# A change to a kernel

A Trainium2 kernel in raw Bass. Each change is traced through the code before it is run; then its result is given, and at the end why.

## The inputs

From the reference program:

~~~python
kernel_name = 'mk_adj_resnorm_d4_adj_r2_af9d91'
~~~

The reference program's inputs, by name, type and shape:

~~~text
x: float32 [64, 128, 128]
adj: float32 [64, 128, 128]
L0_gnn_W_rel: float32 [128, 128]
L0_gnn_b_rel: float32 [128]
L0_gnn_W_root: float32 [128, 128]
L0_gnn_ln_gamma: float32 [128]
L0_gnn_ln_beta: float32 [128]
L1_gnn_w_se: float32 [3, 128]
L1_gnn_b_se: float32 [3]
L1_gnn_conv1_w: float32 [128, 128, 1]
L1_gnn_bn1_g: float32 [128]
L1_gnn_bn1_b: float32 [128]
L1_gnn_bn1_m: float32 [128]
L1_gnn_bn1_v: float32 [128]
L1_gnn_conv2_w: float32 [128, 128, 17]
L1_gnn_bn2_g: float32 [128]
L1_gnn_bn2_b: float32 [128]
L1_gnn_bn2_m: float32 [128]
L1_gnn_bn2_v: float32 [128]
L1_gnn_w_msg: float32 [128, 128]
L1_gnn_b_msg: float32 [128]
L1_gnn_w_ih: float32 [384, 256]
L1_gnn_b_ih: float32 [384]
L1_gnn_w_hh: float32 [384, 128]
L1_gnn_b_hh: float32 [384]
L2_gnn_W0: float32 [256, 128]
L2_gnn_b0: float32 [256]
L2_gnn_W1: float32 [128, 256]
L2_gnn_b1: float32 [128]
L3_gnn_eps: float32 [1]
L3_gnn_W1: float32 [128, 256]
L3_gnn_b1: float32 [256]
L3_gnn_W2: float32 [256, 128]
L3_gnn_b2: float32 [128]
~~~

## The kernel

This version passes the check below. Parts that the changes do not touch are left out, as marked.

~~~python
from contextlib import ExitStack
import numpy as np
import concourse.bass as bass
from concourse import mybir
F32 = mybir.dt.float32
U32 = mybir.dt.uint32
ALU = mybir.AluOpType
ACT = mybir.ActivationFunctionType
X = mybir.AxisListType.X
B, N, D = 64, 128, 128
LEAF = 16
# ... lines 12 to 28 stand in the diff
        out[f"cut{s}"] = c == (r // s) * s + s // 2 - 1 + (r % s >= s // 2)
    for s in range(7):
        h = 1 << s
        out[f"upper{s}"] = (r // (2 * h) == c // (2 * h)) & (r % (2 * h) < h) & (c % (2 * h) >= h)
    return np.stack([out[n] for n in PLANES], 1).astype(np.float32)
def leaf_consts():
    i = np.arange(LEAF)
    eye = np.eye(LEAF, dtype=np.float32)
    row = np.concatenate([i, i - 100, eye.ravel(), eye[::-1].ravel()]).astype(np.float32)
    return np.broadcast_to(row, (128, row.size)).copy()
class Steps:
# ... lines 40 to 46 left out
    def go(self, ins):
        self.n += 1
        ins.then_inc(self.sem, 1)
        return self.n
    def after(self, count):
        self.eng.wait_ge(self.sem, count)
    def rewind(self):
        self.eng.sem_clear(self.sem)
        self.n = 0
def graph_net(nc, args, outs):
    ctx = ExitStack()
    with ctx:
        def sb(name, shape, dt=F32):
            return ctx.enter_context(nc.sbuf_tensor(name, shape, dt))
        def sem(name):
# ... lines 62 to 68 stand in the diff
        rows_dram = scratch("rows_dram", (B * len(ROWS) * N,))
        x2_dram = scratch("x2_dram", (B, N, D))
        vt_dram = scratch("vt_dram", (B, N, N))
        plane = sb("plane", [N, len(PLANES), N])
        big_a = sb("big_a", [128, N * N])
        big_b = sb("big_b", [128, N * N])
        small = sb("small", [128, 64])
        psum = ctx.enter_context(nc.psum_tensor("psum", [128, 8, 512], F32))
        pl = {n: plane[:, i, :] for i, n in enumerate(PLANES)}
        ident = pl["ident"]
        def over(ap, count, axis=1):
            ap = ap.unsqueeze(axis)
            shape = list(ap.shape)
            shape[axis] = count
            return ap.broadcast_to(shape)
        adj_g = big_b[0:B, :].rearrange("g (i j) -> g i j", i=N)
# ... lines 85 to 100 stand in the diff
        leafc = sb("leafc", [128, 2 * LEAF + 2 * LEAF * LEAF])
        lane_at = 0
        def lane(*shape):
            nonlocal lane_at
            size = int(np.prod(shape))
            flat = big_b[:, lane_at:lane_at + size]
# ... lines 107 to 115 left out
        l_s = lane(64, LQ)
        l_rot = lane(4, LQ, 2, LEAF)
# ... lines 118 to 123 stand in the diff
        g_ds = sb("g_ds", [B, N])
        g_zs = sb("g_zs", [B, N])
        g_on = sb("g_on", [B, N])
        g_rank = sb("g_rank", [B, N])
# ... lines 128 to 135 left out
        vloop = sem("vector_loop_step")
        root_wanted = sem("root_wanted")
        root_ready = sem("root_ready")
        tri_ready = sem("tri_ready")
        tri_stored = sem("tri_stored")
# ... lines 141 to 146 left out
        def S(name):
            if name not in all_sem:
                all_sem[name] = sem(name)
            return all_sem[name]
        block = ctx.enter_context(nc.Block())
        A = args
        g1 = lambda i: gs[:, i:i + 1]
        def v_laplacian(v, st):
# ... lines 155 to 157 left out
            v.tensor_copy(disq[:, :], deg[:, :]).then_inc(root_wanted, 1)
            v.wait_ge(root_ready, 1)
            st(v.reciprocal(disq[:, :], disq[:, :]))
            diag = big_b[0:B, ::N + 1]
            st(v.tensor_tensor(diag, diag, deg[:, :], ALU.subtract))
            st(v.tensor_tensor(adj_g, adj_g, over(disq[:, :], N, 2), ALU.mult))
            st(v.tensor_tensor(adj_g, adj_g, over(disq[:, :], N, 1), ALU.mult))
            st(v.tensor_tensor(lap_g, adj_g, adj_g.rearrange("g i j -> g j i"), ALU.add))
# ... lines 166 to 259 stand in the diff
            st(v.tensor_scalar(g1(20), g1(20), 1e-30, None, ALU.max))
            st(v.reciprocal(g1(21), g1(20)))
            st(v.tensor_scalar(tri[:, :, :], tri[:, :, :], g1(21), None, ALU.mult))
            st(v.scalar_tensor_tensor(gvec[:, 0, :], tri[:, 1, :], -1.0, tri[:, 1, :], ALU.mult, ALU.max))
            cut = gvec[:, 0, LEAF - 1:N - 1:LEAF]
# ... lines 265 to 267 left out
            v.sem_inc(tri_ready, 1)
        def v_leaves(v, st, lp):
# ... lines 270 to 277 left out
            per = lambda ap: over(ap, LEAF, 2)
# ... lines 279 to 311 left out
            GAM, Y, R, P, R_INV, P_INV = range(6)
# ... lines 313 to 325 left out
            with v.Fori(0, SWEEPS) as sw:
# ... lines 327 to 350 left out
                lp(v.tensor_reduce(at3, t3, X, ALU.add))
                dl = at3[:, 0, :]
                v.tensor_copy(t1, at3[:, 1, :]).then_inc(root_wanted, 1)
                lp(v.tensor_tensor(t16(4)[:, :, 1:LEAF], oh[:, :, 0:LEAF - 1], d16[:, :, 1:LEAF], ALU.mult))
# ... lines 355 to 361 stand in the diff
                lp(v.tensor_tensor(t0, t0, t1, ALU.add))
                lp(v.scalar_tensor_tensor(el, t0, 0.5, t4, ALU.mult, ALU.mult))
# ... lines 364 to 375 left out
                v.tensor_copy(rt2[:, 1, :], rt_).then_inc(root_wanted, 1)
                lp.go(v.tensor_tensor(sm, dl, dl1, ALU.add))
                lp(v.tensor_tensor(df, df, fl2, ALU.mult))
                for out, x in ((sg1, sm), (sg2, df), (t5, g)):
                    n_sign = lp.go(v.tensor_scalar(out, x, 0.0, 2.0, ALU.is_ge, ALU.mult))
                lp.after(n_sign)
                lp.go(v.tensor_tensor(bbm, rows(i16), per(m), ALU.is_lt))
# ... lines 383 to 389 stand in the diff
                lp.go(v.tensor_tensor(q_, q_, rt2[:, 0, :], ALU.add))
# ... lines 391 to 402 left out
                for i in reversed(range(L1)):
                    j = i + 1
                    n_r = lp.go(v.scalar_tensor_tensor(pair(R, j), over(pstate, 2, 2), 1e-36, b_or_0[:, :, :, i], ALU.max, ALU.add))
                    n_d = lp.go(v.scalar_tensor_tensor(prod_d, pstate, 1e-36, dsig[:, :, i], ALU.max, ALU.mult))
# ... lines 407 to 411 left out
                    n_p = lp.go(v.tensor_tensor(pstate, hist(GAM, i), hist(Y, i), ALU.mult))
# ... lines 413 to 418 left out
                v.wait_ge(S("rotated"), sw + 1)
                v.tensor_copy(l_cs[:, :], l_seq[:, 2:4]).then_inc(root_wanted, 1)
# ... lines 421 to 448 left out
                v.tensor_copy(t2, t1).then_inc(root_wanted, 1)
# ... lines 450 to 480 left out
                lp.go(v.copy_predicated(b16[:, :, up], kw.bitcast(U32)[:, :, dn], ebit[:, :, up]))
# ... lines 482 to 488 stand in the diff
                lp(v.tensor_tensor(t5, t0, t1, ALU.mult))
# ... lines 490 to 521 left out
            v.wait_ge(S("rotated"), SWEEPS + 1)
            v.sem_inc(leaves_ready, 1)
        def p_rotate(p, lp):
            p.sem_inc(S("rotated"), 1)
            with p.Fori(0, SWEEPS) as sw:
                p.wait_ge(S("rotations_ready"), sw + 1)
# ... lines 528 to 539 left out
        GS = tuple(WIDE // s for s in LEVELS)
        NSOLVE = tuple(B // g for g in GS)
        SOLVES = tuple(sum(NSOLVE[:i]) for i in range(len(LEVELS)))
# ... lines 543 to 553 left out
        col = {n: cols[:, i, :] for i, n in enumerate(col_names)}
        def v_level_rows(v, st, lp, lev):
# ... lines 556 to 571 left out
            zb, db = blocks(g_z[:, :]), blocks(g_d[:, :])
# ... lines 573 to 581 left out
            live, key = gvec[:, 1, :], gvec[:, 2, :]
# ... lines 583 to 606 left out
                    st(v.tensor_copy(slot_i[part], pl["iota"][part, cols_i]))
                else:
                    st(v.tensor_copy(slot_i[part].rearrange("g (b i) -> g b i", i=il), over(pl["iota"][part, 0:il], nbl, 1)))
# ... lines 610 to 638 left out
            R = {n: blocks(g_rows[:, i, :]) for i, n in enumerate(ROWS)}
# ... lines 640 to 649 left out
            st.go(v.tensor_scalar(apart, pl["iota"][0:B, :], 1000.0, 1000.0, ALU.mult, ALU.add))
# ... lines 651 to 655 left out
            wide = nb == 2
# ... lines 657 to 661 left out
            if wide:
                for b in range(nb):
                    half = slice(b * B, (b + 1) * B)
# ... lines 665 to 669 left out
            dd_, t_, r_, rt, h_, x_, m_ = (c(i) for i in range(7))
            for k in range(1, blk):
                at = lambda ap: ap[:, :, k]
                bf = lambda ap: ap[:, :, k - 1]
                q0, zk = bf(r_q), at(r_zk2)
                n_t = lp.go(v.tensor_tensor(t_, q0, zk, ALU.add))
                n_d = lp.go(v.tensor_tensor(dd_, at(r_far), bf(r_far), ALU.subtract))
                if nb < 4:
                    lp.after(n_t)
                    n_h = lp.go(v.scalar_tensor_tensor(h_, t_, r_tol2, t_, ALU.mult, ALU.mult))
# ... lines 680 to 683 left out
                    n_x = lp.go(v.scalar_tensor_tensor(x_, q0, rt, dd_, ALU.mult, ALU.mult))
# ... lines 685 to 688 left out
                else:
                    n_r = lp.go(v.tensor_tensor(r_, q0, zk, ALU.mult))
                    lp.after(n_t)
                    n_h = lp.go(v.tensor_tensor(h_, t_, t_, ALU.mult))
# ... lines 693 to 696 left out
                    n_h = lp.go(v.tensor_tensor(h_, h_, r_tol2, ALU.mult))
                    lp.after(n_i)
                    n_x = lp.go(v.tensor_tensor(x_, rt, dd_, ALU.mult))
# ... lines 700 to 709 left out
            if wide:
                for b in range(nb):
                    half = slice(b * B, (b + 1) * B)
# ... lines 713 to 723 left out
            zp, tau, cc, ss, skp, nrm, w0_, w1_ = (sc(i) for i in range(9, 17))
            st(v.memset(fl(10), 1.0))
            st(v.tensor_tensor(cur(tau), bef(pq), cur(zk2), ALU.add))
            st(v.tensor_copy(fl(9), fl(1)))
            st(v.tensor_scalar(sc_w[:, 9:11, :], sc_w[:, 9:11, :], 1e-30, None, ALU.max))
            st(v.tensor_copy(sc_w[:, 11:13, :], sc_w[:, 9:11, :]))
            v.sem_inc(root_wanted, 1)
            v.wait_ge(root_ready, N + SWEEPS * 4 + lev + SOLVES[lev] * (ROOT_ITERS + 1) + 1)
            st(v.reciprocal(sc_w[:, 13:15, :], sc_w[:, 11:13, :]))
            st(v.tensor_tensor(sc_w[:, 13:15, :], sc_w[:, 13:15, :], sc_w[:, 9:11, :], ALU.mult))
            st(v.tensor_tensor(sc_w[:, 9:11, :], sc_w[:, 11:13, :], sc_w[:, 13:15, :], ALU.add))
            st(v.tensor_scalar(sc_w[:, 9:11, :], sc_w[:, 9:11, :], 2.0 ** -21, None, ALU.mult))
            st(v.tensor_scalar(fl(7), fl(3), 0.0, 2.0, ALU.is_ge, ALU.mult))
# ... lines 737 to 761 left out
            p_row, w_row = g_rows[:, ROWS.index("pole"), :], g_rows[:, ROWS.index("weight"), :]
# ... lines 763 to 771 left out
        def v_level_merge(v, st, lp, lev):
# ... lines 773 to 782 left out
            allg = lambda ap: over(ap, gs_, 1)
            perp = lambda ap: over(ap, blk, 2)
            q = lambda i: ms[:, i, 0:gs_]
            (gap, last, wsum, wn, right, org, wc, sgm, eta, fe, dfe, y0, dy, cc, aa, qq, num, den, t0, t1, on,
             own_w, own_d, offv, le, wd, qx) = (q(i) for i in range(27))
            diag_c, super_c = pl[f"diag{blk}"][:, 0:blk], pl[f"super{blk}"][:, 0:blk]
            nroot = N + SWEEPS * 4 + lev + 1 + SOLVES[lev] * (ROOT_ITERS + 1)
            with v.Fori(0, nsolve) as i:
                cb = lambda n: col[n][:, bass.ds(i * gs_, gs_)]
                loaded = 16 * sum(NSOLVE[x] * (N // LEVELS[x]) for x in range(lev)) + 16 * nb
                v.wait_ge(S("scan_rows_in"), i * (16 * nb) + loaded)
# ... lines 794 to 844 left out
                with v.Fori(0, ROOT_ITERS) as it:
# ... lines 846 to 850 left out
                    n_y = lp.go(v.tensor_tensor(dy, gap, y0, ALU.subtract))
                    n_c = lp.go(v.scalar_tensor_tensor(cc, fe, 1.0, sgm, ALU.add, ALU.mult))
                    lp.after(n_y)
                    n_b = lp.go(v.tensor_tensor(t0, dfe, dy, ALU.mult))
# ... lines 855 to 865 left out
                    v.tensor_copy(qq, qx).then_inc(root_wanted, 1)
                    lp(v.tensor_scalar(le, aa, 0.0, None, ALU.is_le))
                    v.wait_ge(root_ready, i * (ROOT_ITERS + 1) + it + (nroot + 1))
# ... lines 869 to 939 left out
                    lp(p.tensor_tensor(perm, over(pl["iota"], GB, 1), over(rank_c[:, :], N, 2), ALU.subtract))
# ... lines 941 to 950 left out
        flat = lambda t: t.rearrange("p g n -> p (g n)")
# ... lines 952 to 972 left out
        at = 0
# ... lines 974 to 1064 left out
                def root(k):
                    a.wait_ge(S("ln_wanted"), i * 3 + k)
                    a.activation(ln_s[:, 2, :], ln_s[:, 2, :], ACT.Sqrt).then_inc(S("ln_ready"), 1)
# ... lines 1068 to 1090 left out
        def transposes(t, bank, src, ready, parts=N):
# ... lines 1092 to 1167 left out
                v.tensor_tensor(vhT, vhT, over(pl["above"], FB, 1), ALU.mult).then_inc(S("vhT_ready"), 1)
# ... lines 1169 to 1197 left out
        def a_tail(a):
            with a.Fori(0, NF) as i:
                def root(k):
                    a.wait_ge(S("ln_wanted"), i * 2 + (3 * NF + k))
                    a.activation(ln_s[:, 2, :], ln_s[:, 2, :], ACT.Sqrt).then_inc(S("ln_ready"), 1)
# ... lines 1203 to 1213 left out
                a.copy(flat(c2t), psum[:, 1, :]).then_inc(S("c2_ready"), 1)
                a.wait_ge(S("vf_ps"), i + 1)
                a.copy(flat(vf), psum[:, 3, :]).then_inc(S("vf_ready"), 1)
                a.wait_ge(S("aggT_ps"), i + 1)
                a.copy(flat(aggT), psum[:, 4, :]).then_inc(S("aggT_ready"), 1)
                a.wait_ge(S("hid_ps"), i + 1)
                a.activation(flat(hT0), psum[:, 5, :], ACT.Relu, bias=par[:, 8:9]).then_inc(S("hid_ready"), 1)
                a.activation(flat(hT1), psum[:, 6, :], ACT.Relu, bias=par[:, 9:10]).then_inc(S("hid_ready"), 1)
                root(3)
                a.wait_ge(S("h3_ps"), i + 1)
                a.copy(flat(hT3), psum[:, 1, :]).then_inc(S("h3_ready"), 1)
                a.wait_ge(S("hid3_ps"), i + 1)
                a.activation(flat(hT0), psum[:, 2, :], ACT.Relu, bias=par[:, 10:11]).then_inc(S("hid3_ready"), 1)
                a.activation(flat(hT1), psum[:, 3, :], ACT.Relu, bias=par[:, 11:12]).then_inc(S("hid3_ready"), 1)
                root(4)
        def t_tail(t):
            with t.Fori(0, NF) as i:
# ... lines 1231 to 1275 left out
                t.matmul(psum[:, 6, :], w0T[:, D:2 * D], flat(aggT), start=True, stop=True).then_inc(S("hid_ps"), 1)
# ... lines 1277 to 1293 left out
                t.matmul(psum[:, 3, :], w3a[:, D:2 * D], flat(hT3), start=True, stop=True).then_inc(S("hid3_ps"), 1)
                t.wait_ge(S("hid3_ready"), i * 2 + 2)
                for g in range(FB):
                    t.matmul(pg(4, g), hT0[:, g, :], w3b[:, 0:D], start=True, stop=False)
                    t.matmul(pg(4, g), hT1[:, g, :], w3b[:, D:2 * D], start=False, stop=False)
# ... lines 1299 to 1304 stand in the diff
            v_front(v, st, lp)
            v.wait_ge(S("x2_stored"), 16 * NF + 16)
# ... lines 1307 to 1313 left out
            for b in range(NBATCH):
                bs = slice(b * GB, (b + 1) * GB)
# ... lines 1316 to 1325 left out
        def _(a):
            def root(n, ap):
                a.wait_ge(root_wanted, n)
# ... lines 1329 to 1337 stand in the diff
                root(sw * 4 + (base + 3), l_cs[:, :])
                root(sw * 4 + (base + 4), l_s[:, 23, :])
            base += SWEEPS * 4
            wide = lambda t: t.rearrange("p g n -> p (g n)")
            pall = lambda b: psum[:, b:b + 4, :].rearrange("p b n -> p (b n)")
            vt_at = lambda g0: vt[:, bass.ds(g0, GB), :]
            for lev, blk in enumerate(LEVELS):
# ... lines 1345 to 1347 left out
                with a.Fori(0, NSOLVE[lev]) as i:
                    for u in range(subs):
                        a.wait_ge(S("w_ps"), i * subs + (NBATCH * lev + u + 1))
                        a.copy(m_w, pall(0)).then_inc(S("w_copied"), 1)
                        a.wait_ge(S("y_ps"), i * subs + (NBATCH * lev + u + 1))
# ... lines 1353 to 1358 left out
                    for u in range(subs):
                        a.wait_ge(S("sec_ps"), i * subs + (NBATCH * lev + u + 1))
                        a.copy(m_w, pall(0)).then_inc(S("secT_copied"), 1)
# ... lines 1362 to 1364 left out
                base += NSOLVE[lev] * (ROOT_ITERS + 1)
            a_tail(a)
        @block.tensor
# ... lines 1368 to 1373 stand in the diff
            t.sem_inc(S("sec_free"), 1)
            for lev, blk in enumerate(LEVELS):
                t.wait_ge(S("merged"), lev + 1)
                t.transpose(psum[0:B, 0, 0:N], col["dn"], ident)
                t.transpose(psum[0:B, 1, 0:N], col["zn"], ident).then_inc(S("to_graph"), 1)
# ... lines 1379 to 1383 left out
                bank = lambda b, g: psum[:, b + g // 4, (g % 4) * N:(g % 4 + 1) * N]
                subs = GS[lev] // GB
                with t.Fori(0, NSOLVE[lev]) as i:
                    one = lambda g: vt[:, bass.ds(g, 1), :].rearrange("p o n -> p (o n)")
                    for u in range(subs):
# ... lines 1389 to 1396 left out
                        ins.then_inc(S("y_ps"), 1)
                        t.wait_ge(S("y_ps"), i * subs + done)
# ... lines 1399 to 1416 left out
            t_tail(t)
# ... lines 1418 to 1437 stand in the diff
            for lev in range(len(LEVELS)):
                p_level(p, pool_lp, lev)
        @block.sync
        def _(sy):
# ... lines 1442 to 1459 left out
            for dst, src in loads:
                sy.dma_start(dst, src).then_inc(S("weights_in"), 16)
# ... lines 1462 to 1466 left out
            with sy.Fori(0, NF - 1) as i:
                sy.wait_ge(S("adjT_ps"), i + 1)
                sy.dma_start(adjb, ad[:, bass.ds(i * FB + FB, FB), :]).then_inc(S("x_in"), 16)
                sy.wait_ge(S("x1_ready"), i + 1)
                sy.dma_start(xin, xd[:, bass.ds(i * FB + FB, FB), :]).then_inc(S("x_in"), 16)
                sy.wait_ge(S("x2_ready"), i + 2)
                sy.dma_start(x2d[:, bass.ds(i * FB, FB), :], x2o).then_inc(S("x2_stored"), 16)
            sy.wait_ge(S("x2_ready"), NF + 1)
            sy.dma_start(x2d[:, B - FB:, :], x2o).then_inc(S("x2_stored"), 16)
            sy.wait_ge(S("x2_stored"), NF * 16 + 16)
# ... lines 1477 to 1489 stand in the diff
            sy.wait_ge(leaves_ready, 1)
# ... lines 1491 to 1496 left out
            for b in range(NL):
                rr = slice(b * LEAF, (b + 1) * LEAF)
                sy.dma_start(vt[rr, :, rr], leaf_v_dram[:, b].rearrange("g c r -> c g r")).then_inc(leaves_in, 16)
            sy.dma_start(col["dn"], leaf_d_dram.rearrange("g n -> n g"), allow_slow_non_contiguous=True).then_inc(leaves_in, 16)
            for lev in range(len(LEVELS)):
# ... lines 1502 to 1506 left out
                sy.wait_ge(S("rows_stored"), 16 * sum(N // x for x in LEVELS[:lev + 1]))
                sy.wait_ge(S("merged"), lev + 1)
                with sy.Fori(0, NSOLVE[lev]) as i:
                    for kinds, free, came in ((slice(0, 4), "deflate_spread", "scan_rows_in"),
                                              (slice(4, len(ROWS)), "solved", "pole_rows_in")):
                        sy.wait_ge(S(free), i + (SOLVES[lev] + 1))
                        of_block = rows_dram.rearrange("(b r g n) -> b r g n", b=nb, r=len(ROWS), g=B)
                        for b in range(nb):
                            rr = slice(b * blk, (b + 1) * blk)
                            src = of_block[b][kinds, bass.ds(i * GS[lev], GS[lev]), :]
# ... lines 1517 to 1523 stand in the diff
            sy.dma_start(xin, x2d[:, 0:FB, :]).then_inc(S("tail_in"), 16)
            with sy.Fori(0, NF - 1) as i:
                sy.wait_ge(S("vh_ps"), i + 1)
                sy.dma_start(adjb, ad[:, bass.ds(i * FB + FB, FB), :]).then_inc(S("tail_in"), 16)
                sy.wait_ge(S("vc_ps"), i + 1)
                sy.dma_start(vhT, vd[:, bass.ds(i * FB + FB, FB), :]).then_inc(S("tail_in"), 16)
                sy.wait_ge(S("x3_ready"), i + 1)
                sy.dma_start(xin, x2d[:, bass.ds(i * FB + FB, FB), :]).then_inc(S("tail_in"), 16)
                sy.wait_ge(S("out_ready"), i + 2)
                sy.dma_start(od[:, bass.ds(i * FB, FB), :], out4).then_inc(S("out_stored"), 16)
# ... lines 1534 to 1565 left out
~~~

## The check

Each version is built for the chip and then run in the instruction-level simulator with its race detector on. The run must end, and the outputs must be finite and agree with the reference within bounds. A version can fail by a data race, a semaphore race, a deadlock, NaN or inf, wrong values, a read of memory that it has not written, or a refusal by the build. The simulator fills memory that was never written with NaN and refuses most reads of bytes that still belong to an earlier tile.

## Change 1, to the kernel above

~~~diff
--- before.py
+++ after.py
@@ -12,17 +12,18 @@
 NL = N // LEAF
 LQ = NL // 2
 LEVELS = (32, 64, 128)
-PANEL = 8
+PANELS = ((0, 2), (2, 4)) + tuple((b0, 8) for b0 in range(6, N - 2, 8))
+TILES = 1
 SWEEPS = 40
 ROOT_ITERS = 8
 GB = 16
 EPS = 2.0 ** -24
 ROWS = ("w_keep", "w_new", "e_keep", "e_new", "pole", "weight", "z")
-PLANES = (["ident", "iota", "above", f"cut{LEVELS[0]}"] + [f"block{s}" for s in LEVELS]
+PLANES = (["ident", "iota", "above", "own", f"cut{LEVELS[0]}"] + [f"block{s}" for s in LEVELS]
           + [f"{n}{s}" for s in LEVELS for n in ("diag", "super")] + [f"upper{s}" for s in range(7)])
 def planes():
     r, c = np.arange(N)[:, None], np.arange(N)[None, :]
-    out = {"ident": r == c, "iota": c + 0 * r, "above": c > r}
+    out = {"ident": r == c, "iota": c + 0 * r, "above": c > r, "own": r % 4 == c}
     for s in LEVELS:
         out[f"block{s}"] = r // s == c // s
         out[f"diag{s}"], out[f"super{s}"] = c == r % s, c == r % s - 1
@@ -62,7 +63,8 @@
             return ctx.enter_context(nc.semaphore(name))
         def scratch(name, shape):
             return nc.dram_tensor(name, shape, F32, kind="Internal").ap()
-        reflector_dram = scratch("reflector_dram", (B, N, N))
+        pairs_dram = scratch("pairs_dram", (B, N, 3, N))
+        lap_dram = scratch("lap_dram", (B, N, N))
         tri_dram = scratch("tri_dram", (2, B, N))
         leaf_d_dram = scratch("leaf_d_dram", (B, N))
         leaf_v_dram = scratch("leaf_v_dram", (B, NL, LEAF, LEAF))
@@ -85,16 +87,34 @@
         lap_g = big_a[0:B, :].rearrange("g (i j) -> g i j", i=N)
         iota_g = pl["iota"][0:B, :]
         HALF = N // 2
-        mat_flat = big_a[:, 0:HALF * N]
-        mat = mat_flat.rearrange("p (r j) -> p r j", r=HALF)
-        outer_vw, outer_wv = big_b[:, 0:HALF * N], big_b[:, HALF * N:N * N]
-        tri_h = sb("tri", [128, 2, N])
-        tau_h = sb("tau_all", [128, N])
+        PAIRS = 2 * 8
+        AW = N + PAIRS
+        SLOTS = B if TILES == 1 else 128
+        SPAN, OWNED, MW = 128 // TILES, B // TILES, SLOTS // TILES
+        a_at = 0
+        def carve(*shape):
+            nonlocal a_at
+            size = int(np.prod(shape))
+            flat = big_a[:, a_at:a_at + size]
+            a_at += size
+            names = " ".join("abcd"[:len(shape)])
+            return flat.rearrange(f"p ({names}) -> p {names}", **dict(zip("abcd", shape)))
+        anode = carve(B, AW)
+        past = carve(N, PAIRS)
+        terms = carve(N, 4 + PAIRS)
+        a_masked = a_at
+        v_masked = carve(16, MW)
+        carve(16, 4)
+        left = carve(8, N)
+        w_rows = sb("w_rows", [128, 4, N])
+        scan_part = sb("dot_parts", [128, PAIRS, 4])
+        v_rows = big_b.rearrange("p (k n) -> p k n", n=N)
+        tri_h = sb("tri", [128, 3, N])
+        tau_h = tri_h[:, 2, :]
         gvec_h = sb("gvec", [128, 7, N])
         gs_h = sb("gs", [128, 40])
-        half_h = sb("half", [128, 2])
-        local_h = sb("local", [128, 2, HALF])
-        tri, tau_all, gvec, gs = tri_h[0:B], tau_h[0:B], gvec_h[0:B], gs_h[0:B]
+        tri_g = sb("tri_g", [B, 3, N]) if TILES > 1 else tri_h[0:B]
+        tri, tau_all, gvec, gs = tri_g[:, 0:2], tri_g[:, 2], gvec_h[0:B], gs_h[0:B]
         deg = sb("deg", [B, N])
         disq = sb("disq", [B, N])
         tau_k = sb("tau_k", [N, B])
@@ -118,6 +138,7 @@
         l_h = lane(LQ, 6 * LEAF)
         l_bz = lane(2, LQ, LEAF)
         vt = sb("vt", [N, B, N])
+        right = vt.rearrange("p (q e) n -> p q e n", e=8)
         cols = sb("cols", [N, 8, B])
         g_d = sb("g_d", [B, N])
         g_z = sb("g_z", [B, N])
@@ -166,94 +187,122 @@
             st(v.tensor_scalar(adj_g, lap_g, -0.5, None, ALU.mult))
             v.sem_inc(S("lap_ready"), 1)
         def v_tridiagonal(v, st, lp):
-            st(v.memset(tau_h[:, :], 0.0))
             st(v.memset(tri_h[:, :, :], 0.0))
-            st(v.memset(gs_h[:, 0:2], 0.0))
-            st(v.memset(gs_h[:, 1:2], 1.0))
-            for h in range(2):
-                st(v.memset(half_h[h * B:(h + 1) * B, h:h + 1], 1.0))
-                st(v.memset(half_h[h * B:(h + 1) * B, 1 - h:2 - h], 0.0))
-            even, odd = half_h[:, 0:1], half_h[:, 1:2]
-            h1 = lambda i: gs_h[:, i:i + 1]
-            kc, kc1 = h1(0), h1(1)
-            al, s2x, s2, nz, rt, t0, t1, be, db, tau, pv, a2, nnz, nz1, b1 = (h1(i) for i in range(2, 17))
-            v.wait_ge(S("mat_in"), 32)
-            def step(b0, i, u):
-                w = N - b0
-                io = pl["iota"][:, b0:]
-                x2, vv, pp, ww, one, row, junk = (gvec_h[:, j, 0:w] for j in range(7))
-                whole = junk
-                win = mat[:, b0 // 2:, b0:]
-                vw = outer_vw[:, 0:w * w // 2].rearrange("p (r j) -> p r j", j=w)
-                wv = outer_wv[:, 0:w * w // 2].rearrange("p (r j) -> p r j", j=w)
-                vl, wl = local_h[:, 0, 0:w // 2], local_h[:, 1, 0:w // 2]
-                k1 = b0 + u + 1
-                own = slice(u * B, (u + 1) * B)
-                row_k = mat_flat[own, bass.ds(i * N + (b0 // 2 * N + b0), w)]
-                lp.go(v.tensor_copy(row[0:B], row_k))
-                lp(v.tensor_copy(row[B:], row_k))
-                lp.go(v.tensor_copy(al, row[:, bass.ds(i * 2 + (u + 1), 1)]))
-                lp.go(v.tensor_copy(tri_h[:, 0, bass.ds(i * 2 + (b0 + u), 1)], row[:, bass.ds(i * 2 + u, 1)]))
-                lp(v.scalar_tensor_tensor(x2, io, kc1, row, ALU.is_gt, ALU.mult))
-                lp(v.tensor_tensor_reduce(junk, x2, x2, 1.0, 0.0, ALU.mult, ALU.add, s2x))
-                lp(v.scalar_tensor_tensor(s2, al, al, s2x, ALU.mult, ALU.add))
-                v.tensor_scalar(rt, s2, 1e-30, None, ALU.max).then_inc(root_wanted, 1)
+            st(v.memset(w_rows[:, :, :], 0.0))
+            st(v.memset(gs_h[:, 0:1], 1e-30))
+            v.sem_inc(S("tiny_set"), 1)
+            h1 = lambda i: gs_h[0:SLOTS, i:i + 1]
+            s2x, s2, rt, nz, nnz, nz1, t1, t0, be, db, b1, tau, pv, a2, half_tau2, neg_tau, bs = (h1(i) for i in range(1, 18))
+            vec = lambda i: gvec_h[0:SLOTS, i, :]
+            col, stale, base, red, scaled, coef, junk = (vec(i) for i in range(7))
+            own = pl["own"][0:SLOTS, 0:4]
+            V = v_rows[0:SLOTS]
+            P, T = past[0:SLOTS], terms[0:SLOTS]
+            d_, e_, tau_ = (tri_h[0:SLOTS, i, :] for i in range(3))
+            v.wait_ge(S("rows_zero"), 1)
+            def reflect(k, j):
+                x = slice(k + 2, N)
+                al = col[:, k + 1:k + 2]
+                n_x = lp.go(v.tensor_tensor_reduce(junk[:, x], col[:, x], col[:, x], 1.0, 0.0, ALU.mult, ALU.add, s2x))
+                lp.go(v.tensor_copy(d_[:, k:k + 1], col[:, k:k + 1]))
+                if j > 0:
+                    lp.go(v.tensor_copy(P[:, k + 1:, 2 * j - 1], w_rows[0:SLOTS, (k - 1) % 4, k + 1:]))
+                lp.after(n_x)
+                v.scalar_tensor_tensor(s2, al, al, s2x, ALU.mult, ALU.add).then_inc(root_wanted, 1)
                 lp.go(v.tensor_scalar(nz, s2x, 0.0, None, ALU.is_gt))
-                lp.go(v.tensor_scalar(t1, al, 0.0, -1.0, ALU.is_ge, ALU.mult))
-                lp.go(v.tensor_scalar(one, io, kc1, None, ALU.is_equal))
-                lp(v.tensor_scalar(nnz, s2x, 0.0, -1.0, ALU.is_gt, ALU.mult))
+                n_t = lp.go(v.tensor_scalar(t1, al, 0.0, -1.0, ALU.is_ge, ALU.mult))
+                n_z = lp.go(v.tensor_scalar(nnz, s2x, 0.0, -1.0, ALU.is_gt, ALU.mult))
+                lp.after(n_t)
                 lp.go(v.tensor_scalar(t1, t1, 0.5, None, ALU.add))
+                lp.after(n_z)
                 lp(v.tensor_scalar(nz1, nnz, 1.0, None, ALU.add))
-                v.wait_ge(root_ready, i * 2 + (k1 + 1))
+                v.wait_ge(root_ready, k + 2)
                 lp(v.reciprocal(t0, rt))
                 lp(v.scalar_tensor_tensor(t0, s2, t0, rt, ALU.mult, ALU.add))
                 lp(v.scalar_tensor_tensor(t0, t0, t1, al, ALU.mult, ALU.subtract))
-                lp.go(v.scalar_tensor_tensor(b1, t0, nnz, nz1, ALU.mult, ALU.add))
-                lp.go(v.scalar_tensor_tensor(be, t0, nz, al, ALU.mult, ALU.add))
-                lp(v.tensor_tensor(db, t0, nz, ALU.mult))
-                lp.go(v.reciprocal(b1, b1))
-                lp(v.scalar_tensor_tensor(t0, be, 0.0, be, ALU.is_equal, ALU.add))
-                n_t = lp.go(v.reciprocal(t0, t0))
-                n_v = lp.go(v.scalar_tensor_tensor(vv, x2, b1, one, ALU.mult, ALU.add))
-                lp.after(n_t)
-                lp.go(v.tensor_tensor(tau, t0, db, ALU.mult))
-                lp.after(n_v)
-                n_p = lp.go(v.tensor_tensor(vw, win, over(vv, w // 2, 1), ALU.mult))
+                n_b = lp.go(v.scalar_tensor_tensor(b1, t0, nnz, nz1, ALU.mult, ALU.add))
+                n_e = lp.go(v.scalar_tensor_tensor(be, t0, nz, al, ALU.mult, ALU.add))
+                lp.go(v.tensor_tensor(db, t0, nz, ALU.mult))
+                lp.after(n_b)
+                n_b = lp.go(v.reciprocal(b1, b1))
+                lp.after(n_e)
+                n_e = lp.go(v.scalar_tensor_tensor(bs, be, 0.0, be, ALU.is_equal, ALU.add))
+                lp.after(n_b)
+                v.tensor_scalar(V[:, k, x], col[:, x], b1, None, ALU.mult).then_inc(S("v_row"), 1)
+                lp.after(n_e)
+                n_e = lp.go(v.reciprocal(bs, bs))
+                lp.go(v.tensor_copy(e_[:, k:k + 1], be))
+                lp.after(n_e)
+                lp(v.tensor_tensor(tau, bs, db, ALU.mult))
+                n_h = lp.go(v.scalar_tensor_tensor(half_tau2, tau, 0.5, tau, ALU.mult, ALU.mult))
+                lp.go(v.tensor_scalar(neg_tau, tau, -1.0, None, ALU.mult))
+                lp.go(v.tensor_copy(tau_[:, k:k + 1], tau))
+            def advance(k, u, size):
+                j, w = u, N - k - 1
+                live = slice(k + 1, N)
+                vk = V[:, k, live]
+                many = 2 * j
+                if u < size - 1:
+                    stale_col = psum[0:SLOTS, 2 + (u + 1) // 4, (u + 1) % 4 * N + k + 1:(u + 1) % 4 * N + N]
+                    if j:
+                        lp.go(v.tensor_copy(coef[:, 0:many:2], P[:, k + 1, 1:many:2]))
+                        lp(v.tensor_copy(coef[:, 1:many:2], P[:, k + 1, 0:many:2]))
+                        lp(v.tensor_tensor(T[:, live, 0:many], P[:, live, 0:many], over(coef[:, 0:many], w, 1), ALU.mult))
+                        lp(v.tensor_reduce(base[:, live], T[:, live, 0:many], X, ALU.add))
+                    v.wait_ge(S("columns_ps"), k_panel + 1)
+                    if j:
+                        lp(v.tensor_tensor(base[:, live], base[:, live], stale_col, ALU.add))
+                    else:
+                        lp(v.tensor_copy(base[:, live], stale_col))
+                v.wait_ge(S("v_row"), k + 1)
+                lp(v.tensor_copy(P[:, live, 2 * j], vk))
+                v.wait_ge(S("y_ps"), (k + 1) * TILES)
+                y = psum[0:SLOTS, 0, 0:4 * (w + many)].rearrange("p (r n) -> p r n", r=4)
+                if j:
+                    dots = y[:, :, w:].rearrange("p r d -> p d r")
+                    n_d = lp.go(v.tensor_tensor(part[:, 0:many, :], dots, over(own, many, 1), ALU.mult))
+                n_y = lp.go(v.tensor_tensor(T[:, live, 0:4], y[:, :, 0:w].rearrange("p r n -> p n r"), over(own, w, 1), ALU.mult))
+                if j:
+                    lp.after(n_d)
+                    lp(v.tensor_reduce(coef[:, 0:many], part[:, 0:many, :], X, ALU.add))
+                    lp.go(v.tensor_tensor(T[:, live, 4:4 + many], P[:, live, 0:many], over(coef[:, 0:many], w, 1), ALU.mult))
+                lp.after(lp.n)
+                lp(v.tensor_reduce(red[:, live], T[:, live, 0:4 + many], X, ALU.add))
+                n_p = lp.go(v.tensor_tensor_reduce(junk[:, live], red[:, live], vk, 1.0, 0.0, ALU.mult, ALU.add, pv))
+                lp.go(v.tensor_scalar(scaled[:, live], red[:, live], neg_tau, None, ALU.mult))
                 lp.after(n_p)
-                lp(v.tensor_reduce(pp[:, 0:w // 2], vw, X, ALU.add))
-                for h in range(2):
-                    src = slice(h * B, (h + 1) * B)
-                    for dst in (slice(0, B), slice(B, 2 * B)):
-                        n_p = lp.go(v.tensor_scalar(whole[dst, h::2], pp[src, 0:w // 2], tau[src], None, ALU.mult))
-                lp.go(v.tensor_copy(tri_h[:, 1, bass.ds(i * 2 + (b0 + u), 1)], be))
-                lp.go(v.tensor_copy(tau_h[:, bass.ds(i * 2 + (b0 + u), 1)], tau))
-                lp.go(v.tensor_copy(row_k, vv[own, :]))
-                n_v = lp.go(v.tensor_scalar(vl, vv[:, 0::2], even, None, ALU.mult))
-                lp.after(n_v)
-                n_w = lp.go(v.tensor_tensor_reduce(ww, whole, vv, 1.0, 0.0, ALU.mult, ALU.add, pv))
-                lp.after(n_v)
-                lp.go(v.scalar_tensor_tensor(vl, vv[:, 1::2], odd, vl, ALU.mult, ALU.add))
-                lp.after(n_w)
-                lp(v.scalar_tensor_tensor(a2, pv, -0.5, tau, ALU.mult, ALU.mult))
-                lp(v.scalar_tensor_tensor(ww, vv, a2, whole, ALU.mult, ALU.add))
-                lp(v.scalar_tensor_tensor(ww, io, kc, ww, ALU.is_gt, ALU.mult))
-                lp(v.tensor_scalar(wl, ww[:, 0::2], even, None, ALU.mult))
-                lp(v.scalar_tensor_tensor(wl, ww[:, 1::2], odd, wl, ALU.mult, ALU.add))
-                v.sem_inc(S("outer_wanted"), 1)
-                lp.go(v.tensor_scalar(gs_h[:, 0:2], gs_h[:, 0:2], 1.0, None, ALU.add))
-                lp(v.tensor_tensor(vw, over(vl, w, 2), over(ww, w // 2, 1), ALU.mult))
-                lp(v.tensor_tensor(win, win, vw, ALU.subtract))
-                v.wait_ge(S("outer_ready"), i * 2 + k1)
-                lp(v.tensor_tensor(win, win, wv, ALU.subtract))
-                lp.rewind()
-            for b0 in range(0, N, PANEL):
-                last_panel = b0 + PANEL >= N
-                with v.Fori(0, PANEL // 2 - last_panel) as i:
-                    step(b0, i, 0)
-                    step(b0, i, 1)
-                if last_panel:
-                    step(b0, PANEL // 2 - 1, 0)
-            st(v.tensor_copy(tri[:, 0, N - 1:N], mat_flat[B:, HALF * N - 1:HALF * N]))
+                lp(v.tensor_tensor(a2, pv, half_tau2, ALU.mult))
+                if k >= 4:
+                    v.wait_ge(S("w_stored"), (k - 3) * 16 * TILES)
+                wn = w_rows[0:SLOTS, k % 4, live]
+                v.scalar_tensor_tensor(wn, vk, a2, scaled[:, live], ALU.mult, ALU.add).then_inc(S("w_row"), 1)
+                v.wait_ge(S("w_row"), k + 1)
+                if u < size - 1:
+                    lp(v.tensor_tensor(base[:, live], base[:, live], wn, ALU.add))
+                    lp(v.scalar_tensor_tensor(col[:, live], vk, wn[:, 0:1], base[:, live], ALU.mult, ALU.add))
+            part = scan_part[0:SLOTS]
+            for k_panel, (b0, size) in enumerate(PANELS):
+                v.wait_ge(S("first_ps"), k_panel + 1)
+                lp(v.tensor_copy(col[:, b0:], psum[0:SLOTS, 2, b0:N]))
+                for u in range(size):
+                    reflect(b0 + u, u)
+                    advance(b0 + u, u, size)
+                    lp.rewind()
+                b1_ = b0 + size
+                for q in range(16):
+                    v.wait_ge(S("update_ps"), 16 * k_panel + q + 1)
+                    trailing = anode[:, q % 2 * 32:q % 2 * 32 + 32, b1_:N].rearrange("p (e q) n -> p e q n", q=8)[:, :, q // 2, :]
+                    upd = psum[:, 4 + q % 4, 0:4 * (N - b1_)].rearrange("p (e n) -> p e n", e=4)
+                    v.tensor_tensor(trailing, trailing, upd, ALU.add).then_inc(S("update_read"), 1)
+            v.wait_ge(S("update_read"), 16 * len(PANELS))
+            v.wait_ge(S("first_ps"), len(PANELS) + 1)
+            st(v.tensor_copy(d_[:, N - 2:N - 1], psum[0:SLOTS, 2, N - 2:N - 1]))
+            st(v.tensor_copy(e_[:, N - 2:N - 1], psum[0:SLOTS, 2, N - 1:N]))
+            v.wait_ge(S("columns_ps"), len(PANELS) + 1)
+            st(v.tensor_copy(d_[:, N - 1:N], psum[0:SLOTS, 2, 2 * N - 1:2 * N]))
+            if TILES > 1:
+                v.sem_inc(S("tri_slots"), 1)
+                v.wait_ge(S("tri_in"), 16 * TILES)
             big2 = gvec[:, 0:2, :]
             st(v.scalar_tensor_tensor(big2, tri[:, :, :], -1.0, tri[:, :, :], ALU.mult, ALU.max))
             st(v.tensor_reduce(g1(20), big2.rearrange("g a n -> g (a n)"), X, ALU.max))
@@ -355,7 +404,7 @@
                 lp(v.tensor_reduce(dl1, t16(4)[:, :, 1:LEAF], X, ALU.add))
                 lp.go(v.tensor_tensor(df, dl1, dl, ALU.subtract))
                 lp(v.tensor_scalar(t4, at3[:, 2, :], -2.0, 1.0, ALU.mult, ALU.add))
-                v.wait_ge(root_ready, sw * 4 + (N + 1))
+                v.wait_ge(root_ready, sw * 4 + (N - 1 + 1))
                 lp(v.tensor_scalar(t0, t1, 1e-30, None, ALU.max))
                 lp(v.reciprocal(t0, t0))
                 lp(v.tensor_tensor(t0, t0, at3[:, 1, :], ALU.mult))
@@ -383,7 +432,7 @@
                 for out in (sg1, sg2, t5):
                     n_sign = lp.go(v.tensor_scalar(out, out, -1.0, None, ALU.add))
                 lp.after(n_sign)
-                v.wait_ge(root_ready, sw * 4 + (N + 2))
+                v.wait_ge(root_ready, sw * 4 + (N - 1 + 2))
                 lp(v.reciprocal(l_s[:, 46:48, :], rt2))
                 lp.go(v.tensor_tensor(q_, l_s[:, 46, :], t1, ALU.mult))
                 lp(v.tensor_tensor(t2, l_s[:, 47, :], rt_, ALU.mult))
@@ -482,7 +531,7 @@
                 lp(v.tensor_tensor(tb_, oh, per(act), ALU.mult))
                 cs4, c4, s4 = l_cs[:, :], l_cs[:, 0], l_cs[:, 1]
                 tmp = l_t[:, 4:6]
-                v.wait_ge(root_ready, sw * 4 + (N + 4))
+                v.wait_ge(root_ready, sw * 4 + (N - 1 + 4))
                 lp.go(v.tensor_scalar(tmp, cs4, 1e-30, None, ALU.max))
                 lp(v.reciprocal(t0, t2))
                 lp.go(v.reciprocal(tmp, tmp))
@@ -1299,6 +1348,73 @@
                     ins = t.matmul(pg(4, g), ones[:, :], b_o3, start=False, stop=True)
                 ins.then_inc(S("gin_ps"), 1)
         WEIGHT_DMAS = 24
+        pair_cols = lambda t_, n: t_[:, :].rearrange("p (t s) n -> p t s n", t=TILES)[:, :, :, n]
+        def a_tridiagonal(a):
+            slots_v = psum[:, 1, 0:SLOTS].rearrange("p (t s) -> p t s", t=TILES)[:, :, 0:OWNED]
+            slots_w = psum[:, 1, N:N + SLOTS].rearrange("p (t s) -> p t s", t=TILES)[:, :, 0:OWNED]
+            per = OWNED // 4
+            first = a_masked
+            by_tile = [big_a[:, first + i * per * MW:first + i * per * MW + per * (MW + 4)]
+                       .rearrange("p (q m) -> p q m", q=per)[:, :, 0:4] for i in range(TILES)]
+            a.wait_ge(S("tiny_set"), 1)
+            a.wait_ge(S("masks_zero"), 3)
+            for b0, size in PANELS:
+                for u in range(size):
+                    k = b0 + u
+                    a.wait_ge(root_wanted, k + 2)
+                    a.activation(gs_h[0:SLOTS, 3:4], gs_h[0:SLOTS, 2:3], ACT.Sqrt, bias=gs_h[0:SLOTS, 0:1]).then_inc(root_ready, 1)
+                    a.wait_ge(S("v_node_ps"), k + 1)
+                    for i in range(TILES):
+                        a.copy(by_tile[i], slots_v[:, i].rearrange("p (q r) -> p q r", r=4)).then_inc(S("v_weights"), 1)
+                    a.copy(pair_cols(anode, N + 2 * u + 1), slots_v).then_inc(S("v_column"), 1)
+                    a.wait_ge(S("w_node_ps"), k + 1)
+                    a.copy(pair_cols(anode, N + 2 * u), slots_w).then_inc(S("w_column"), 1)
+        def t_tridiagonal(t):
+            whole = pl["ident"][0:SLOTS, 0:SLOTS]
+            for k_panel, (b0, size) in enumerate(PANELS + ((N - 2, 2),)):
+                if k_panel:
+                    t.wait_ge(S("update_read"), 16 * k_panel)
+                else:
+                    t.wait_ge(S("anode_in"), 16)
+                for u in range(size):
+                    src = pair_cols(anode, b0 + u)
+                    if TILES > 1:
+                        src = src.unsqueeze(2).broadcast_to([128, TILES, SPAN // OWNED, OWNED])
+                    else:
+                        src = anode[:, :, b0 + u]
+                    ins = t.transpose(psum[0:SLOTS, 2 + u // 4, u % 4 * N:u % 4 * N + N], src, ident)
+                    if u == 0:
+                        ins.then_inc(S("first_ps"), 1)
+                ins.then_inc(S("columns_ps"), 1)
+                if k_panel == len(PANELS):
+                    break
+                for u in range(size):
+                    k = b0 + u
+                    t.wait_ge(S("v_row"), k + 1)
+                    t.transpose(psum[:, 1, 0:SLOTS], v_rows[0:SLOTS, k, :], whole).then_inc(S("v_node_ps"), 1)
+                    t.wait_ge(S("v_weights"), (k + 1) * TILES)
+                    if k:
+                        t.wait_ge(S("w_column"), k)
+                    wide = N - k - 1 + 2 * u
+                    per = 16 // TILES
+                    for q in range(per):
+                        for i in range(TILES):
+                            g = i * per + q
+                            ins = t.matmul(psum[i * SPAN:i * SPAN + MW, 0, 0:4 * wide], v_masked[:, g, :],
+                                           anode[:, 4 * g:4 * g + 4, k + 1:N + 2 * u], start=q == 0, stop=q == per - 1)
+                            if q == per - 1:
+                                ins.then_inc(S("y_ps"), 1)
+                    t.wait_ge(S("w_row"), k + 1)
+                    t.transpose(psum[:, 1, N:N + SLOTS], w_rows[0:SLOTS, k % 4, :], whole).then_inc(S("w_node_ps"), 1)
+                b1 = b0 + size
+                t.wait_ge(S("left_in"), 32 * b1)
+                t.wait_ge(S("right_in"), 16 * 8 * b1)
+                for q in range(16):
+                    if q >= 4 or k_panel:
+                        t.wait_ge(S("update_read"), 16 * k_panel + max(q - 3, 0))
+                    half = q % 2 * 4
+                    t.matmul(psum[:, 4 + q % 4, 0:4 * (N - b1)], left[:, q // 2, :],
+                             right[:, q // 2, half:half + 4, b1:N], start=True, stop=True).then_inc(S("update_ps"), 1)
         @block.vector
         def _(v):
             st, lp = Steps(v, vstep), Steps(v, vloop)
@@ -1329,9 +1445,8 @@
                 a.activation(ap, ap, ACT.Sqrt).then_inc(root_ready, 1)
             a_front(a)
             root(1, disq[:, :])
-            with a.Fori(0, N - 1) as k:
-                root(k + 2, gs_h[:, 6:7])
-            base = N
+            a_tridiagonal(a)
+            base = N - 1
             with a.Fori(0, SWEEPS) as sw:
                 root(sw * 4 + (base + 1), l_s[:, 22, :])
                 root(sw * 4 + (base + 2), l_s[:, 42:44, :])
@@ -1368,6 +1483,7 @@
         def _(t):
             t.wait_ge(consts_in, 32)
             t_front(t)
+            t_tridiagonal(t)
             t.wait_ge(tri_ready, 1)
             t.transpose(psum[:, 3, 0:B], tau_all[:, :], ident[0:B, 0:B]).then_inc(S("tri_ps"), 1)
             t.sem_inc(S("perm_free"), 1)
@@ -1418,20 +1534,16 @@
         @block.gpsimd
         def _(p):
             p.wait_ge(S("front_done"), 1)
+            p.memset(right, 0.0).then_inc(S("masks_zero"), 1)
+            p.wait_ge(S("lap_ready"), 1)
+            p.memset(left[:, :, :], 0.0).then_inc(S("masks_zero"), 1)
+            p.memset(v_masked[:, :, :], 0.0).then_inc(S("masks_zero"), 1)
+            p.wait_ge(S("lap_stored"), 16)
+            p.memset(v_rows[:, :, :], 0.0).then_inc(S("rows_step"), 1)
+            p.wait_ge(S("rows_step"), 1)
+            p.memset(big_b[:, 1:N * (N - 1):N + 1], 1.0).then_inc(S("rows_zero"), 1)
+            p.wait_ge(tri_ready, 1)
             p.memset(vt[:, :, :], 0.0).then_inc(vt_cleared, 1)
-            def outer(b0, i, u):
-                w = N - b0
-                p.wait_ge(S("outer_wanted"), i * 2 + (b0 + u + 1))
-                p.tensor_tensor(outer_wv[:, 0:w * w // 2].rearrange("p (r j) -> p r j", j=w),
-                                over(local_h[:, 1, 0:w // 2], w, 2), over(gvec_h[:, 1, 0:w], w // 2, 1), ALU.mult)\
-                    .then_inc(S("outer_ready"), 1)
-            for b0 in range(0, N, PANEL):
-                last_panel = b0 + PANEL >= N
-                with p.Fori(0, PANEL // 2 - last_panel) as i:
-                    outer(b0, i, 0)
-                    outer(b0, i, 1)
-                if last_panel:
-                    outer(b0, PANEL // 2 - 1, 0)
             pool_lp = Steps(p, S("pool_loop_step"))
             p_rotate(p, pool_lp)
             p.sem_inc(S("deflate_spread"), 1)
@@ -1477,13 +1589,41 @@
             sy.wait_ge(S("front_done"), 1)
             sy.dma_start(big_b[0:B, :], A["adj"].rearrange("g i j -> g (i j)")).then_inc(adj_g_in, 16)
             sy.wait_ge(S("lap_ready"), 1)
-            for h in range(2):
-                sy.dma_start(mat[h * B:(h + 1) * B], adj_g[:, h::2, :]).then_inc(S("mat_in"), 16)
+            sy.dma_start(lap_dram, adj_g).then_inc(S("lap_stored"), 16)
+            sy.wait_ge(S("lap_stored"), 16)
+            sy.dma_start(anode[:, :, 0:N], lap_dram.rearrange("g i j -> i g j")).then_inc(S("anode_in"), 16)
+            sy.wait_ge(S("rows_zero"), 1)
+            sy.wait_ge(S("masks_zero"), 3)
+            tiles = [(slice(i * SPAN, i * SPAN + OWNED), slice(i * OWNED, (i + 1) * OWNED)) for i in range(TILES)]
+            for slots, graphs in tiles:
+                sy.dma_start(pairs_dram[graphs, N - 2:, 0, :], v_rows[slots, N - 2:, :]).then_inc(tri_stored, 16)
+            by_e = pairs_dram.rearrange("(e q) k c n -> e q k c n", q=8)
+            for k_panel, (b0, size) in enumerate(PANELS):
+                for u in range(size):
+                    k = b0 + u
+                    sy.wait_ge(S("v_row"), k + 1)
+                    for slots, graphs in tiles:
+                        for c in (0, 2):
+                            sy.dma_start(pairs_dram[graphs, k, c, :], v_rows[slots, k, :]).then_inc(S("v_stored"), 16)
+                    sy.wait_ge(S("w_row"), k + 1)
+                    for slots, graphs in tiles:
+                        sy.dma_start(pairs_dram[graphs, k, 1, :], w_rows[slots, k % 4, :]).then_inc(S("w_stored"), 16)
+                    sy.wait_ge(S("v_stored"), 32 * TILES * (k + 1))
+                    sy.wait_ge(S("w_stored"), 16 * TILES * (k + 1))
+                    if u == 0 and k_panel:
+                        sy.wait_ge(S("update_ps"), 16 * k_panel)
+                    for c in range(2):
+                        sy.dma_start(left[2 * u + c::PAIRS, :, :], by_e[:, :, k, c, :]).then_inc(S("left_in"), 16)
+                    for e in range(8):
+                        sy.dma_start(right[e * PAIRS + 2 * u:e * PAIRS + 2 * u + 2, :, e, :],
+                                     by_e[e, :, k, 1:3, :].rearrange("q c n -> c q n")).then_inc(S("right_in"), 16)
+            if TILES > 1:
+                sy.wait_ge(S("tri_slots"), 1)
+                for slots, graphs in tiles:
+                    sy.dma_start(tri_g[graphs], tri_h[slots]).then_inc(S("tri_in"), 16)
             sy.wait_ge(tri_ready, 1)
-            for h in range(2):
-                sy.dma_start(reflector_dram[:, h::2, :], mat[h * B:(h + 1) * B]).then_inc(tri_stored, 16)
             sy.dma_start(tri_dram.rearrange("a g n -> g a n"), tri[:, :, :]).then_inc(tri_stored, 16)
-            sy.wait_ge(tri_stored, 48)
+            sy.wait_ge(tri_stored, 16 * (1 + TILES))
             lanes = tri_dram.rearrange("a g (h w) -> a (g h) w", h=2)
             for a in range(2):
                 sy.dma_start(l_tri[:, a].rearrange("p q i -> p (q i)"), lanes[a]).then_inc(lanes_in, 16)
@@ -1517,7 +1657,7 @@
                             sy.dma_start(row_tiles[rr, kinds, :].rearrange("p r (g n) -> p r g n", n=blk),
                                          src.unsqueeze(0).broadcast_to([blk, src.shape[0], GS[lev], blk])).then_inc(S(came), 16)
             sy.wait_ge(S("eig_done"), 1)
-            vd = reflector_dram.rearrange("g k n -> k g n")
+            vd = pairs_dram[:, :, 0, :].rearrange("g k n -> k g n")
             od = outs["out"].rearrange("g n c -> n g c")
             sy.dma_start(adjb, ad[:, 0:FB, :]).then_inc(S("tail_in"), 16)
             sy.dma_start(vhT, vd[:, 0:FB, :]).then_inc(S("tail_in"), 16)
~~~

### Trace

1. Hunks in the diff's order.
- Constants: `PANEL` becomes `PANELS`, with `TILES = 1`; plane `own` is added.
- DRAM: `pairs_dram` and `lap_dram` replace `reflector_dram`.
- SBUF: `big_a` is carved into `anode`, `past`, `terms`, `v_masked`, a gap and `left`. `w_rows`, `scan_part` and `tri_h` of 3 rows are new. `v_rows` views `big_b`; `right` views `vt`.
- Vector: `v_tridiagonal` is rewritten, using PSUM banks 0, 2, 3 and 4-7.
- Leaf waits on `root_ready` change from `N + c` to `N - 1 + c`.
- New `a_tridiagonal` and `t_tridiagonal`; bank 1 holds the node-major v and w.
- Scalar block: the `a.Fori(0, N - 1)` of roots goes, and `base = N` becomes `base = N - 1`.
- Pool: `outer` goes; memsets and `masks_zero`, `rows_step`, `rows_zero` come.
- Sync: new stores and loads; the `tri_stored` target is 32; `vd` reads `pairs_dram`.

2. Carving: 64*144 = 9216, then 128*16 reaches 11264, 128*20 reaches 13824, 16*64 reaches 14848, the gap reaches 14912, and `left` reaches 15936, below 16384. `by_tile` has pitch 68 over 16 groups, so element (q, r) sits at q*64 + 4q + r, and the last is 1023. That is the slot diagonal, inside `v_masked`.

3. First contents. Is anything read unwritten? `right`, `left` and `v_masked` are zeroed by Pool, and Scalar and sync wait `masks_zero` 3. `v_rows` is zeroed after `lap_stored`, then ones go to 1 + 129m, m = 0..126, which is row m, column m+1. `past` column 2j is written from `vk`, and 2j-1 in `reflect`, before their reads. `w_rows` and `tri_h` are memset. `pairs_dram` gets rows 126 and 127 of c = 0 by the separate store, and rows 0..125 in the loop. Closed.

4. Matmul sizes. `wide = N - k - 1 + 2 * u`: k=0 gives 127, k=1,u=1 gives 128, k=5,u=3 gives 128, k=13,u=7 gives 128. Four times 128 is 512 fp32, exactly one bank. Later panels are smaller. The update takes at most 4*126 = 504. The group starts with `start=q == 0`, alone in bank 0.

5. Arithmetic. `wn` is `vk*a2 + scaled` with `scaled = -tau*red` and `a2 = pv*half_tau2`, so it is minus the usual w, and the update adds. `left` holds (v, w), `right` holds (w, v). The graph of update q and column e is (q%2)*32 + 8e + q//2, as `trailing` selects. Stale w entries below k+1 are finite and meet zeros of v, or land on rows not used again. Closed.

6. Slot reuse. `w_rows` slot k%4 waits `(k - 3) * 16` of `w_stored`, which is the store of k-4. Sync waits each w store before the next, so the count cannot be met by a later DMA. `left_in` is 32 per k, `right_in` 128 per k; the next panel's loads wait `update_ps` 16*k_panel. Update banks wait `update_read` 16*k_panel + max(q-3, 0). No cycle appears inside the reduction.

7. PSUM banks. After `first_ps` Vector copies bank 2 columns `b0:N`, while the remaining transposes of that panel up to u = 3 write bank 2 columns from 128 on. Likewise Scalar's `v_column` copy reads bank 1, and nothing waits `v_column` before the w transpose writes bank 1. The bytes are disjoint. The Trainium skill's PSUM page says two engines in the same bank and quadrant at once collide even on disjoint columns. Whether the race detector judges by bank or by byte is not shown; this stays a possible failure.

8. Root counts, tridiagonal part. `root_wanted` and `root_ready` get 1 for `disq`. The panels cover 2 + 4 + 15*8 = 126 reflections, k = 0..125, where the old loop had 127. Vector waits `k + 2` and Scalar waits `root_wanted, k + 2`, so both end at 127 = N - 1. `base = N - 1` agrees.

9. Leaf part. Scalar runs four roots a sweep from base 127. Vector's changed waits are `sw * 4 + (N - 1 + 1)`, `+ 2` and `+ 4`. At sw = 0 they ask 128, 129 and 131, which the roots supply. After 40 sweeps `root_ready` is 127 + 160 = 287, and `base += SWEEPS * 4` is 287. Closed for the leaves.

10. Levels. Is the lost root also taken out here? `v_level_rows` still has `v.wait_ge(root_ready, N + SWEEPS * 4 + lev + SOLVES[lev] * (ROOT_ITERS + 1) + 1)`. For lev = 0, `SOLVES[0]` is 0, so it asks 128 + 160 + 1 = 289. Just before it, `v.sem_inc(root_wanted, 1)` brings `root_wanted` to 288 (287 from the earlier steps, plus one). The scalar side's root call for the level stands in left-out lines 1345-1347. Those lines are untouched and matched the old base N + 160 = 288 with the old wait of 289, so one root per level fits `base`. With base 287 it yields 288.

11. Can another increment supply the 289th? Scalar's later roots wait on `root_wanted` beyond 288, and those increments come from `v_level_merge` and the later levels, after Vector's blocked wait. `root` waits before it increments: `a.wait_ge(root_wanted, n)`. If the unseen lines instead kept a literal N, Scalar would wait for a `root_wanted` of 289, which Vector cannot give while blocked at 288. Either way both stop. `nroot = N + SWEEPS * 4 + lev + 1 + ...` in `v_level_merge` carries the same surplus of one.

12. Tail of the other engines: sync then waits on `rows_ready` and Pool on `to_node_read`, neither of which can arrive. `tri_stored` reaches 32 (one N-2 store, one tri store), matching `16 * (1 + TILES)`, so the earlier handoff does not block.

13. Weighing. The same-bank accesses of step 7 are met earlier but count only if the detector works by bank. The level wait of step 10 is certain on every schedule: Vector asks for 289 roots where 288 can exist. The forecast is that the reduction and the leaves complete, then the first merge level hangs.

Verdict before the run: it deadlocks (chance of passing: 3 in 100).

### Result

The version failed with a data race.

~~~text
PsumBankConflict: PSUM bank conflict (core 0): DVE READ(psum) and the earlier PE WRITE(psum) both use PSUM bank 2, partitions 0-31, and nothing orders them: the earlier instruction is PE instruction #1826 and engine DVE is only synchronized with PE instructions through #1825.
Prior Instruction I-17036 :  PE Matmult out=[dt.float32@psum_set+1152:[[4096, 64], [1, 128]]] in=[dt.float32@plane_set:[[2688, 128], [1, 128]], dt.float32@big_a_set+1:[[16384, 128], [144, 64]]] start_tensor_calc=True stop_tensor_calc=True is_transpose=True tile_size=(128, 64) tile_position=(0, 0)  update:S[columns_ps]++1
Current Instruction I-246 : DVE TensorCopy wait:S[first_ps]>=1 out=[dt.float32@gvec_set:[[896, 64], [1, 128]]] in=[dt.float32@psum_set+1024:[[4096, 64], [1, 128]]]  update:S[vector_loop_step]++1
~~~

## Trying a fix

Step 7 found this: the `columns_ps` transpose, PE #1826, writes bank 2 while Vector's `first_ps` copy is ordered only through #1825. The final-panel copies and Scalar's `v_column` read of bank 1 share the slip; the patch orders them all and drops step 10's surplus root counts.

~~~diff
--- before.py
+++ after.py
@@ -283,5 +283,5 @@
             part = scan_part[0:SLOTS]
             for k_panel, (b0, size) in enumerate(PANELS):
-                v.wait_ge(S("first_ps"), k_panel + 1)
+                v.wait_ge(S("columns_ps"), k_panel + 1)
                 lp(v.tensor_copy(col[:, b0:], psum[0:SLOTS, 2, b0:N]))
                 for u in range(size):
@@ -296,8 +296,7 @@
                     v.tensor_tensor(trailing, trailing, upd, ALU.add).then_inc(S("update_read"), 1)
             v.wait_ge(S("update_read"), 16 * len(PANELS))
-            v.wait_ge(S("first_ps"), len(PANELS) + 1)
+            v.wait_ge(S("columns_ps"), len(PANELS) + 1)
             st(v.tensor_copy(d_[:, N - 2:N - 1], psum[0:SLOTS, 2, N - 2:N - 1]))
             st(v.tensor_copy(e_[:, N - 2:N - 1], psum[0:SLOTS, 2, N - 1:N]))
-            v.wait_ge(S("columns_ps"), len(PANELS) + 1)
             st(v.tensor_copy(d_[:, N - 1:N], psum[0:SLOTS, 2, 2 * N - 1:2 * N]))
             if TILES > 1:
@@ -778,5 +777,5 @@
             st(v.tensor_copy(sc_w[:, 11:13, :], sc_w[:, 9:11, :]))
             v.sem_inc(root_wanted, 1)
-            v.wait_ge(root_ready, N + SWEEPS * 4 + lev + SOLVES[lev] * (ROOT_ITERS + 1) + 1)
+            v.wait_ge(root_ready, N - 1 + SWEEPS * 4 + lev + SOLVES[lev] * (ROOT_ITERS + 1) + 1)
             st(v.reciprocal(sc_w[:, 13:15, :], sc_w[:, 11:13, :]))
             st(v.tensor_tensor(sc_w[:, 13:15, :], sc_w[:, 13:15, :], sc_w[:, 9:11, :], ALU.mult))
@@ -836,5 +835,5 @@
              own_w, own_d, offv, le, wd, qx) = (q(i) for i in range(27))
             diag_c, super_c = pl[f"diag{blk}"][:, 0:blk], pl[f"super{blk}"][:, 0:blk]
-            nroot = N + SWEEPS * 4 + lev + 1 + SOLVES[lev] * (ROOT_ITERS + 1)
+            nroot = N - 1 + SWEEPS * 4 + lev + 1 + SOLVES[lev] * (ROOT_ITERS + 1)
             with v.Fori(0, nsolve) as i:
                 cb = lambda n: col[n][:, bass.ds(i * gs_, gs_)]
@@ -1384,6 +1383,4 @@
                         src = anode[:, :, b0 + u]
                     ins = t.transpose(psum[0:SLOTS, 2 + u // 4, u % 4 * N:u % 4 * N + N], src, ident)
-                    if u == 0:
-                        ins.then_inc(S("first_ps"), 1)
                 ins.then_inc(S("columns_ps"), 1)
                 if k_panel == len(PANELS):
@@ -1392,8 +1389,8 @@
                     k = b0 + u
                     t.wait_ge(S("v_row"), k + 1)
+                    if k:
+                        t.wait_ge(S("w_column"), k)
                     t.transpose(psum[:, 1, 0:SLOTS], v_rows[0:SLOTS, k, :], whole).then_inc(S("v_node_ps"), 1)
                     t.wait_ge(S("v_weights"), (k + 1) * TILES)
-                    if k:
-                        t.wait_ge(S("w_column"), k)
                     wide = N - k - 1 + 2 * u
                     per = 16 // TILES
@@ -1406,4 +1403,5 @@
                                 ins.then_inc(S("y_ps"), 1)
                     t.wait_ge(S("w_row"), k + 1)
+                    t.wait_ge(S("v_column"), k + 1)
                     t.transpose(psum[:, 1, N:N + SLOTS], w_rows[0:SLOTS, k % 4, :], whole).then_inc(S("w_node_ps"), 1)
                 b1 = b0 + size
~~~

Vector now reads bank 2 only after the panel's last transpose, and PE writes bank 1 only after Scalar's previous read of it. Each added wait names an increment that needs nothing later, so no cycle forms. The level waits ask 288 and onward, matching base 287 if the left-out root calls use `base`, which is likely. The hidden risks are a left-out literal count and wrong values from the new reduction; a pass is somewhat more likely than not. Chance of passing: 62 in 100.

The patched version failed with a data race.

~~~text
PsumBankConflict: PSUM bank conflict (core 0): PE WRITE(psum) and the earlier Activation READ(psum) both use PSUM bank 4, partitions 0-31, and nothing orders them: the earlier instruction is Activation instruction #878 and engine PE is only synchronized with Activation instructions through #877. Two engines may not access one 2048-byte PSUM bank within the same 32-partition quadrant at the same time, reads included and whether or not their bytes overlap (here partitions 0-127 on Activation and 0-127 on PE): the bank is one single-ported RAM per partition and the hardware does not arbitrate. On trn2 the NEFF runs to completion and NRT reports TRAINIUM_NC_ERROR_TYPE_PSUM_COLLISION (NRT_EXEC_COMPLETED_WITH_ERR, code 1004), a colliding read can return corrupted data and a colliding Activation or DVE write is mostly dropped; measured for every pairing of a PE write, an Activation read or write and a DVE read or write in one block, clean across quadrants and across banks. Order the two with a semaphore wait, or put them on different banks. (neuron-cc's scheduler fences such pairs, in a pas
~~~

### A second try, on top of the first

The bank 2 report is gone and the run stops elsewhere, so the first fault was mended and had hidden this one. Activation #878 read bank 4, and the PE write there is synchronized only through #877; the message is cut before its instruction lines. The change names its product semaphore `S("y_ps")`, which the merge levels already use. The reduction raises it once per reflection, 126 times at `TILES` 1. At level 0 Scalar asks `i * subs + (NBATCH * lev + u + 1)`, which starts at 1, so its copy goes before PE's y product. Then #877 is likely the `w_copied` copy and #878 the left-out y copy. PE's own `S("y_ps")` wait is emptied too. Separate counts would repair it; renaming the reduction's increment and wait leaves every level line, printed or not, as it was.

~~~diff
--- before.py
+++ after.py
@@ -257,5 +257,5 @@
                 v.wait_ge(S("v_row"), k + 1)
                 lp(v.tensor_copy(P[:, live, 2 * j], vk))
-                v.wait_ge(S("y_ps"), (k + 1) * TILES)
+                v.wait_ge(S("tri_y_ps"), (k + 1) * TILES)
                 y = psum[0:SLOTS, 0, 0:4 * (w + many)].rearrange("p (r n) -> p r n", r=4)
                 if j:
@@ -1401,5 +1401,5 @@
                                            anode[:, 4 * g:4 * g + 4, k + 1:N + 2 * u], start=q == 0, stop=q == per - 1)
                             if q == per - 1:
-                                ins.then_inc(S("y_ps"), 1)
+                                ins.then_inc(S("tri_y_ps"), 1)
                     t.wait_ge(S("w_row"), k + 1)
                     t.wait_ge(S("v_column"), k + 1)
~~~

With its own semaphore the reduction still asks k + 1 and receives one increment per reflection, while the levels' `y_ps` starts from 0 as their waits expect. The semaphore total is as in the change, since `first_ps` is no longer named. No other printed new name repeats an old one. A left-out name or a later wrong value could still fail the run, but the reduction and leaves have likely been passed. Chance of passing: 77 in 100.

The patched version passed the check.

The run confirms the separate count and the patch as a whole; it was not run on a chip. The patch cures both faults. It gives up the overlap of Vector's first column copy with a panel's remaining transposes. The bank 1 waits, the last panel's wait and the level counts were not tested alone. Which Scalar copies the second message numbers rests on left-out lines.

## Why change 1 failed

The rule that decides the first fault stands in the Trainium skill's PSUM page: two engines in one bank and quadrant at once collide, whatever the columns. Before the change the reduction ran on Vector, Pool and Scalar out of SBUF, so no PSUM order was needed there.

The second fault has another rule. `S(name)` returns the stored semaphore when the name is already in `all_sem`, so one name is one running count. A wait for at least a count passes on increments left by an earlier phase. The levels' waits count from 0 and were sound while nothing before them raised that name.

On a chip the results could be wrong: the page reports `PSUM_COLLISION` and wrong data for colliding reads. With the reused count, Scalar could also copy the bank before PE's y product is in it. The bank 2 lines and the second use of the name are new in this change.

The trace in hindsight. Step 7 described the exact pair, then left it with "Whether the race detector judges by bank or by byte is not shown", and step 13 ranked it below the level wait. The PSUM page cited in that step already makes bank and quadrant the unit. The pair is met in the first panel, long before any merge level.

The level wait of step 10 is supported by its count: the patched version has `N - 1 + SWEEPS * 4` in both places. The hang itself was never run, since each failing run stopped at a bank conflict.

Step 7's second pair, the w transpose against Scalar's `v_column` copy, is closed by `t.wait_ge(S("v_column"), k + 1)`. The patched version also moves the `w_column` wait ahead of the next v transpose, though `root_ready` and `v_row` already order Scalar's `w_column` copy before it.

No step visited the reused name `y_ps`. The second run showed that fault once the first was gone, and the run with `tri_y_ps` passed. Comparing each new semaphore name with the names the later phases wait on would have found it.

To carry over. When several TensorE outputs share a PSUM bank and only the first raises the reader's semaphore, treat the later writes as unordered with that read unless another wait orders them, by bank and quadrant even where the columns differ. Rank such a pair by when it is met, ahead of a later hang. Check each new semaphore name against those already in use: a wait for at least a count passes on another phase's increments.
